# A change to a kernel

A Trainium2 kernel in raw Bass. Each change is traced through the code before it is run; then its result is given, and at the end why.

## The inputs

The reference program's inputs, by name, type and shape:

~~~text
x: float32 [128, 64, 1024]
itok_B_0_7: int32 [128]
itok_B_0_23: int32 [128]
itok_B_3_7: int32 [128]
itok_B_78_3631: int32 [128]
L0_cond_W: float32 [1024, 1024]
L0_cond_Wr: float32 [8, 1024]
L0_cond_A: float32 [8, 16, 1024]
L0_cond_B: float32 [8, 1024, 16]
L1_cond_W: float32 [1024, 1024]
L1_cond_b: float32 [1024]
L1_cond_lora_As: float32 [32, 1024, 16]
L1_cond_lora_Bs: float32 [32, 16, 1024]
L2_cond_weight: float32 [8, 1024, 1024]
L3_cond_log_dt: float32 [64]
L3_cond_C: float32 [64, 64, 2]
L3_cond_log_A_real: float32 [64, 64]
L3_cond_A_imag: float32 [64, 64]
L3_cond_D: float32 [64]
~~~

## The kernel

This version passes the check below. Parts that the changes do not touch are left out, as marked.

~~~python
from contextlib import ExitStack
import concourse.bass as bass
from concourse import mybir
ALU = mybir.AluOpType
ACT = mybir.ActivationFunctionType
AX = mybir.AxisListType
F32 = mybir.dt.float32
F32R = mybir.dt.float32r
I32 = mybir.dt.int32
U32 = mybir.dt.uint32
BF16 = mybir.dt.bfloat16
P = 128
BATCHES, STEPS, D = 128, 64, 1024
KB = D // P
EXPERTS0, RANK = 8, 16
ADAPTERS = 32
ER = EXPERTS0 * RANK
EXPERTS2 = 8
TOK = 512
TILES = BATCHES * STEPS // TOK
TB = TOK // STEPS
SUB = TOK // P
AW = (KB + 1) * RANK
HALF = 512
FW = EXPERTS0 + ER
TW = FW + TB // 2 * RANK
XK = 2
XC = KB // XK
SLOTS = (BATCHES + EXPERTS2) // 2
PLACES = 2 * SLOTS
T_READ, T_WRITE, T_PAR, T_RANK, T_FREE = 0, 144, 288, 360, 432
T_EXPERT, T_COUNT, T_SLOTS = 440, 448, 449
T_WIDTH = 450
FULL = BATCHES // 2
NS = 64
QN, RN = 32, 32
HT = STEPS // TILES
# ... lines 38 to 44 left out
def both(nc, name, shape, ctx):
    return (ctx.enter_context(nc.sbuf_tensor(name + "_hi", shape, F32R)),
            ctx.enter_context(nc.sbuf_tensor(name + "_lo", shape, F32R)))
def raw_under(nc, name, shape):
    size = 4
    for n in shape[1:]:
        size *= n
    return nc.alloc_sbuf_tensor_at(name, shape, F32, offset=nc.sbuf_base - size)
def scope(nc):
    ctx = ExitStack()
    def sb(name, shape, dt=F32):
        return ctx.enter_context(nc.sbuf_tensor(name, shape, dt))
    def ps(name, shape):
        return ctx.enter_context(nc.psum_tensor(name, shape, F32))
    def sem(name):
# ... lines 60 to 76 stand in the diff
        iota_f = sb("iota_f", [P, 144])
        iota_p = sb("iota_p", [P, 1])
        tri = sb("tri", [P, 8, 8])
        eid_i = sb("eid_i", [P, 1], I32)
        eid = sb("eid", [P, 1])
        lang_i = sb("lang_i", [P, BATCHES], I32)
        lang = sb("lang", [P, BATCHES])
        langs = sb("langs", [P, STEPS])
        len_i = sb("len_i", [P, 1], I32)
        oh = sb("oh", [P, 8])
# ... lines 87 to 113 left out
        p_cum = ps("p_cum", [P, HALF])
        p_row = ps("p_row", [P, HALF])
        q_loaded = [sem(f"q_loaded{i}") for i in range(2)]
        s_loaded = [sem(f"s_loaded{i}") for i in range(2)]
        q_diag = sem("q_diag")
        s_diag = sem("s_diag")
        q_hi_ready = sem("q_hi_ready")
        q_ready = sem("q_ready")
        s_hi_ready = sem("s_hi_ready")
        s_ready = sem("s_ready")
# ... lines 124 to 131 stand in the diff
        pool_step = sem("pool_step")
        consts_ready = sem("consts_ready")
        dve_step = sem("dve_step")
        onehot_ready = sem("onehot_ready")
        counted = sem("counted")
        places_ready = sem("places_ready")
        placed = sem("placed")
        decay_rates = sem("decay_rates")
        angles_ready = sem("angles_ready")
        sines_ready = sem("sines_ready")
        with nc.Block() as block:
            @block.sync
            def _(sp):
                def load_s(m, par):
                    sp.wait_ge(s_ready, m + 1)
                    sp.dma_start(s_raw[par][:], io["s0"][bass.ds(m, 1)].rearrange("a p j c -> p (a j) c")
                                 ).then_inc(s_loaded[par], 16)
                load_s(0, 0)
                for j in range(KB):
                    if j >= 2:
                        sp.wait_ge(q_ready, j - 1)
                    sp.dma_start(q_raw[:, j % 2, 0:D], io["w1t"][j]).then_inc(q_loaded[j % 2], 16)
                    sp.dma_start(q_raw[:, j % 2, D:QW], io["a1"][j]).then_inc(q_loaded[j % 2], 16)
# ... lines 155 to 162 left out
                sp.dma_start(ldt[:], io["log_dt"].to_broadcast([P, STEPS])).then_inc(tables_loaded, 16)
                sp.dma_start(lang_i[:], io["lang"].to_broadcast([P, BATCHES])).then_inc(tables_loaded, 16)
                sp.dma_start(eid_i[:], io["expert"]).then_inc(tables_loaded, 16)
                sp.dma_start(len_i[:], io["length"]).then_inc(tables_loaded, 16)
                sp.dma_start(adp_i[:], io["adapter"]).then_inc(tables_loaded, 16)
                sp.dma_start(keep["dskip"][:], io["d"]).then_inc(tables_loaded, 16)
                sp.dma_start(keep["b1"][:], io["b1"]).then_inc(tables_loaded, 16)
                sp.wait_ge(zeros_ready, 1)
                sp.dma_start(io["kpad"][:, 0:P - 1], zrow[:, 0:P - 1]).then_inc(zeros_stored, 16)
                with sp.Fori(1, 4) as i:
# ... lines 173 to 182 stand in the diff
                n = [0]
                def step(ins):
                    n[0] += 1
                    ins.then_inc(pool_step, 1)
                    pool.wait_ge(pool_step, n[0])
                ident = keep["ident"]
                step(pool.memset(ones[:], 1.0))
                step(pool.affine_select(out=keep["ident"][:], in_=ones[:], pattern=[[-1, P]], base=0,
                                        channel_multiplier=1, compare_op=ALU.is_equal, fill=0.0))
                def diag_s(m, par, n):
                    pool.wait_ge(s_loaded[par], 16 * n)
                    blk = s_raw[par][:, bass.ds(m, 1), :].rearrange("p a c -> p (a c)")
# ... lines 195 to 228 left out
                step(pool.affine_select(out=own[:], in_=own[:], pattern=[[-RANK, TB], [0, STEPS]], base=0,
                                   channel_multiplier=1, compare_op=ALU.is_ge, fill=0.0))
                pool.affine_select(out=own[:], in_=own[:], pattern=[[RANK, TB], [0, STEPS]], base=RANK,
                                   channel_multiplier=-1, compare_op=ALU.is_gt, fill=0.0).then_inc(consts_ready, 1)
                with pool.Fori(1, 4) as i:
# ... lines 234 to 236 left out
            def _(act):
                def split_s(m, par, last=False):
# ... lines 239 to 243 left out
                    act.copy(s_parts[par][0][:], s_raw[par][:]).then_inc(s_hi_ready, 1)
                def take_m(m, par, n):
                    act.wait_ge(block_done, m + 2)
                    act.wait_ge(m_stored[par], 16 * n)
                    act.copy(prod[:, par, :], p_g[par][:, 0:D]).then_inc(m_copied, 1)
                    act.wait_ge(m_copied, m + 3)
                    act.dma_start(io["m01"][bass.ds(m, 1)].rearrange("a p c -> p (a c)"), prod[:, par, :]
                                  ).then_inc(m_stored[par], 16)
                act.sem_inc(m_copied, 2)
                act.sem_inc(m_stored[0], 16)
                act.sem_inc(m_stored[1], 16)
                act.wait_ge(s_diag, 1)
                act.copy(s_parts[0][0][:], s_raw[0][:]).then_inc(s_hi_ready, 1)
# ... lines 257 to 259 left out
                for m in range(KB):
# ... lines 261 to 263 left out
                        act.wait_ge(tables_loaded, 16 * TABLES)
                        act.wait_ge(consts_ready, 1)
                        act.activation(sk[:, AR, :], lar[:], ACT.Exp, bias=keep["zero"][:]).then_inc(decay_rates, 1)
                    if m == 2:
                        act.wait_ge(angles_ready, 1)
                        zero = keep["zero"][:]
                        act.activation(sk[:, MAG, :], co[:, DRE, :], ACT.Exp, bias=zero).then_inc(sines_ready, 1)
                        act.activation(sk[:, SI, :], co[:, UF, :], ACT.Sin, bias=zero, scale=TWO_PI
                                       ).then_inc(sines_ready, 1)
# ... lines 273 to 280 stand in the diff
                    dve.wait_ge(s_hi_ready, m + 1)
                    dve.tensor_tensor(s_parts[par][1][:], s_raw[par][:], s_parts[par][0][:], ALU.subtract
                                      ).then_inc(s_ready, 1)
                def take_a(m, par):
                    dve.wait_ge(block_done, m + 2)
                    dst = pa[:, :, bass.ds(m, 1), :].rearrange("p s a r -> p s (a r)")
                    dve.tensor_copy(dst, p_g[par][:, D:QW].rearrange("p (s r) -> p s r", r=RANK)
                                    ).then_inc(a_copied, 1)
                counts = {}
# ... lines 290 to 299 left out
                def batch_experts():
                    step(dve.tensor_copy(eid[:], eid_i[:]))
                    step(dve.tensor_scalar(eid[:], eid[:], 0.0, float(EXPERTS2 - 1), ALU.max, ALU.min))
# ... lines 303 to 316 left out
                def slot_tables():
# ... lines 318 to 350 left out
                    step(dve.tensor_copy(tf[:, T_EXPERT:T_EXPERT + 8], used[:, 2, :]))
                    step(dve.tensor_copy(tf[:, T_COUNT:T_COUNT + 1], used[:, 1, 7:8]))
                    step(dve.tensor_copy(tf[:, T_SLOTS:T_SLOTS + 1], end[0:1, 7:8]))
                    step(dve.tensor_copy(keep["tbl"][:], tf[:]))
                def gate_biases():
                    step(dve.tensor_scalar(keep["adapter"][:], adp_i[:], 0, ADAPTERS - 1, ALU.max, ALU.min))
# ... lines 357 to 439 left out
            def _(pe):
                def product(m, par, first=False):
# ... lines 442 to 444 left out
                    hi, lo = s_parts[par]
                    for j in range(KB):
                        if first:
# ... lines 448 to 455 left out
                product(0, 0, first=True)
                product(1, 1)
                pe.wait_ge(onehot_ready, 1)
                pe.matmul(p_cum[:, 0:8], before[:], oh[:], start=True, stop=True)
                pe.matmul(p_cum[:, 8:16], ones[:], oh[:], start=True, stop=True).then_inc(counted, 1)
                with pe.Fori(1, 4) as i:
                    product(2 * i, 0)
                    product(2 * i + 1, 1)
                pe.wait_ge(places_ready, 1)
                pe.matmul(p_row[0:1, 0:PLACES], iota_p[:], ohp[:], start=True, stop=True)
                pe.matmul(p_row[0:1, PLACES:2 * PLACES], ones[:, 0:1], ohp[:], start=True, stop=True)
# ... lines 467 to 481 stand in the diff
        ba_hi, ba_lo = both(nc, "ba_tile", [P, TB * RANK], ctx)
        w_raw = sb("w_raw", [P, D])
        b_hi, b_lo = both(nc, "b1_tile", [P, D], ctx)
        g_parts = [both(nc, f"g{i}", [P, TOK], ctx) for i in range(2)]
        h1_hi, h1_lo = both(nc, "h1", [P, TOK], ctx)
        ranks0 = sb("ranks0", [P, SUB, FW])
        scratch = ranks0[:].rearrange("p s c -> p (s c)")[:, 0:TOK]
        ranks1_by_token = sb("ranks1_by_token", [P, SUB, P])
        with_lo = sb("with_lo", [P, TW])
        x2_out = sb("x2_out", [P, 2, TOK])
# ... lines 492 to 495 left out
        wt = sb("wt", [P, 5, SUB])
        turns = sb("turns", [P, 3, HT, QN])
        decay = sb("decay", [P, 2, HT, QN])
        whole = scratch[:, 0:3 * HT * QN].rearrange("p (i h q) -> p i h q", i=3, h=HT)
        acoef = turns[:, 1]
        kout = decay[0:QN, 0]
        p_out = [ps(f"p_out{i}", [P, TOK]) for i in range(4)]
        p_tok = [ps(f"p_tok{i}", [P, TOK]) for i in range(2)]
        p_h1 = ps("p_h1", [P, TOK])
# ... lines 505 to 511 stand in the diff
        fixed_ready = sem("fixed_ready")
        m_hi_ready = sem("m_hi_ready")
        m_ready = sem("m_ready")
        zeros_ready = sem("rank_zeros_ready")
        x_hi_ready = sem("x_hi_ready")
        x_ready = sem("x_ready")
        pa_hi_ready = sem("pa_hi_ready")
        pa_ready = sem("pa_ready")
        b_hi_ready = sem("b_hi_ready")
        b_ready = sem("b_ready")
        ranks_done = sem("ranks_done")
        out_done = sem("out_done")
# ... lines 524 to 547 left out
        k_copied = sem("k_copied")
# ... lines 549 to 554 left out
        def x_chunk(par, part, c):
            return x_parts[par][part][:, c * XK:(c + 1) * XK, :]
        def raw_chunk(par, c):
            return x_raw[par][:, c * XK:(c + 1) * XK, :]
        with nc.Block() as block:
            @block.sync
            def _(sp):
                def adapters_of(t):
                    return [sp.value_load(adapter[0:1, bass.ds(t * TB + b, 1)], min_val=0,
                                          max_val=ADAPTERS - 1) for b in range(TB)]
                def load_pa(t, slots):
                    for half in range(2):
                        sp.wait_ge(pa_ready, t * 4 + (2 * half + 2))
                        for b in range(TB // 2):
                            sp.dma_start(pa_raw[:, b, :],
                                         io["pa"][bass.ds(slots[half * TB // 2 + b], 1)].rearrange("a p c -> p (a c)")
                                         ).then_inc(pa_loaded, 16)
                def load_b(t, slots):
                    sp.wait_ge(b_ready, t + 1)
                    for b in range(TB):
                        sp.dma_start(w_raw[b * RANK:(b + 1) * RANK, :],
                                     io["b1r"][bass.ds(slots[b], 1)].rearrange("a r c -> (a r) c")
                                     ).then_inc(b_loaded, 16)
                def load_x(t, par):
                    sp.wait_ge(out_done, t * KB)
                    for c in range(XC):
                        sp.dma_start(raw_chunk(par, c),
                                     io["xt"][bass.ds(t, 1), :, c * XK:(c + 1) * XK, :].rearrange("a p k n -> p (a k) n")
# ... lines 583 to 594 stand in the diff
                    slots = adapters_of(t)
                    load_pa(t, slots)
                    load_x(t, par)
                    load_b(t, slots)
                with sp.Fori(0, TILES // 2 - 1) as i:
# ... lines 600 to 605 stand in the diff
                pool.sem_inc(b_ready, 1)
                def split_pa(t):
                    for half in range(2):
                        pool.wait_ge(pa_loaded, t * (TB * 16) + 16 * (TB // 2) * (half + 1))
                        pool.wait_ge(ranks_done, t + 1)
                        raw = pa_raw[:].rearrange("p b (k r) -> p b k r", r=RANK)
                        hi, lo = [by_token[:, half, :, part, FW:TW].rearrange("p k (b r) -> p b k r", r=RANK)
                                  for part in range(2)]
                        cols = slice(half * TB // 2 * RANK, (half + 1) * TB // 2 * RANK)
                        last_hi, last_lo = [part[:, cols].rearrange("p (b r) -> p b r", r=RANK)
# ... lines 616 to 624 left out
                def split_b(t):
                    pool.wait_ge(b_loaded, 16 * TB * (t + 1))
                    pool.wait_ge(out_done, t * KB + KB)
# ... lines 628 to 631 left out
                def store_k(t):
                    pool.wait_ge(k_ready, t + 1)
                    pool.dma_start(io["kpad"][bass.ds(t * HT, HT), P - 1:P - 1 + D].rearrange(
# ... lines 635 to 639 left out
                with pool.Fori(0, TILES - 1) as t:
# ... lines 641 to 643 left out
                split_b(TILES - 1)
                store_k(TILES - 1)
            @block.scalar
            def _(act):
                def x_hi(t, par, chunks):
                    for c in chunks:
                        act.wait_ge(x_loaded[c], t * 16 + 16)
                        act.copy(x_chunk(par, 0, c), raw_chunk(par, c)).then_inc(x_hi_ready, 1)
# ... lines 652 to 658 left out
                def take(t, o):
                    act.wait_ge(out_done, t * KB + o + KB + 1)
# ... lines 661 to 664 left out
                    act.dma_start(io["x2"][bass.ds(t * TB, TB), :, o, :].rearrange("b p n -> p b n"),
                                  x2_out[:, o % 2, :].rearrange("p (b n) -> p b n", b=TB)
                                  ).then_inc(out_stored[o % 2], 16)
                def waves(t):
                    act.wait_ge(k_phases, t + 1)
                    act.activation(turns[:], turns[:], ACT.Sin, bias=keep["zero"][:], scale=TWO_PI).then_inc(k_waves, 1)
                    act.activation(decay[:], decay[:], ACT.Exp, bias=keep["zero"][:]).then_inc(k_waves, 1)
                def tile(t, par, ahead=True):
                    for o in range(KB):
                        if ahead and o < 2:
                            x_hi(t + 1, 1 - par, range(o * XC // 2, (o + 1) * XC // 2))
# ... lines 676 to 682 stand in the diff
                act.sem_inc(out_stored[1], 16)
                act.wait_ge(fixed_loaded, 32)
                act.copy(fixed[:, :, 0], fixed_raw).then_inc(fixed_hi_ready, 1)
                x_hi(0, 0, range(XC))
                gates(0)
                for n in range(KB + 1):
                    act.wait_ge(m_loaded[n], 16)
                    act.copy(m_hi[:, n, :], m_raw[:, n, :]).then_inc(m_hi_ready, 1)
                with act.Fori(0, TILES // 2 - 1) as i:
                    tile(2 * i, 0)
                    tile(2 * i + 1, 1)
                tile(TILES - 2, 0)
                tile(TILES - 1, 1, ahead=False)
                for n in range(2):
                    act.wait_ge(out_stored[n], 16 * (TILES * KB // 2 + 1))
            @block.vector
            def _(dve):
                def x_lo(t, par):
                    for c in range(XC):
                        dve.wait_ge(x_hi_ready, t * XC + c + 1)
                        dve.tensor_tensor(x_chunk(par, 1, c), raw_chunk(par, c), x_chunk(par, 0, c),
# ... lines 704 to 715 left out
                def gates(t):
# ... lines 717 to 725 left out
                    bias = keep["gate_bias"][:, bass.ds(t * SUB, SUB), :]
# ... lines 727 to 745 left out
                    h0 = ranks0[:, :, 8:FW].rearrange("p s (e r) -> p s e r", r=RANK)
                    step(dve.scalar_tensor_tensor(h0, h0, 2.0, lg[:, 2, :, :, None].to_broadcast([P, SUB, 8, RANK]),
# ... lines 748 to 762 left out
                def ranks1(t):
                    dve.wait_ge(ranks_done, t + 2)
                    dve.wait_ge(out_done, t * KB + KB)
# ... lines 766 to 770 left out
                def k_angles(t):
                    co = keep["co"][:, :, bass.ds(t * HT, HT)]
# ... lines 773 to 789 left out
                def k_tables(t):
                    co = keep["co"][:, :, bass.ds(t * HT, HT)]
                    dve.wait_ge(k_waves, 2 * t + 2)
                    for i in range(3):
                        dve.tensor_tensor(turns[:, i], turns[:, i], decay[:, min(i, 1)], ALU.mult
                                          ).then_inc(k_parts, 1)
                    dve.wait_ge(k_parts, t * 5 + 3)
                    for i, part in ((1, CR), (2, CI)):
                        dve.tensor_tensor(turns[:, i], turns[:, i], co[:, part, :, None].to_broadcast(wide),
                                          ALU.mult).then_inc(k_parts, 1)
                    dve.wait_ge(k_parts, t * 5 + 5)
                    dve.tensor_tensor(acoef, turns[:, 1], turns[:, 2], ALU.add).then_inc(k_coefs, 1)
                def k_take(t):
                    dve.wait_ge(k_done, t + 1)
                    dve.tensor_copy(kout, p_gt[0:QN, 0:HT * RN].rearrange(
                        "q (h r) -> q h r", r=RN)).then_inc(k_copied, 1)
                    dve.wait_ge(k_copied, t + 1)
                    dve.tensor_tensor(kout[0:1, :, 0], kout[0:1, :, 0], keep["dskip"][:, bass.ds(t * HT, HT)],
                                      ALU.add).then_inc(k_ready, 1)
                def tile(t, par, ahead=True):
                    ranks1(t)
# ... lines 811 to 823 stand in the diff
                dve.tensor_tensor(fixed[:, :, 1], fixed_raw, fixed[:, :, 0], ALU.subtract
                                  ).then_inc(fixed_ready, 1)
                x_lo(0, 0)
                dve.wait_ge(zeros_ready, 1)
                take_tokens(0)
                gates(0)
                gated(0, 0)
                for n in range(KB + 1):
                    dve.wait_ge(m_hi_ready, n + 1)
                    dve.tensor_tensor(m_lo[:, n, :], m_raw[:, n, :], m_hi[:, n, :], ALU.subtract
                                      ).then_inc(m_ready, 1)
                with dve.Fori(0, TILES // 2 - 1) as i:
                    tile(2 * i, 0)
                    tile(2 * i + 1, 1)
                tile(TILES - 2, 0)
                tile(TILES - 1, 1, ahead=False)
            @block.tensor
            def _(pe):
                def three(out, w_hi, w_lo, v_hi, v_lo, start=False, stop=False):
                    pe.matmul(out, w_hi, v_hi, start=start, stop=False)
                    pe.matmul(out, w_hi, v_lo, start=False, stop=False)
                    return pe.matmul(out, w_lo, v_hi, start=False, stop=stop)
                def first_products(t, par):
                    x_hi, x_lo = x_parts[par]
                    pe.wait_ge(x_ready, t * XC + XC)
# ... lines 849 to 862 left out
                def turn_ranks(t):
                    pe.wait_ge(tok_taken, t * (2 * SUB) + (2 * SUB + 4))
                    for s in range(SUB):
                        pe.matmul(p_h1[:, s * P:(s + 1) * P], ranks1_by_token[:, s, :], keep["ident"][:],
                                  start=(s == 0), stop=False)
                def kernel_rows(t):
                    pe.wait_ge(k_coefs, t + 1)
                    pe.sem_inc(pe_passed, 1)
                    for h in range(HT):
                        last = pe.matmul(p_gt[0:QN, h * RN:(h + 1) * RN], acoef[:, h, :], turns[:, 0, h, :],
                                         start=True, stop=True)
                    last.then_inc(k_done, 1)
                def turn_gates(t, first=False):
                    pe.wait_ge(gexp_ready, t + 1)
                    if not first:
                        pe.wait_ge(k_copied, t)
                    for s in range(SUB):
                        last = pe.transpose(p_gt[:, s * P:(s + 1) * P], ranks0[:, s, 8:FW], keep["ident"][:])
                    last.then_inc(gates_turned, 1)
                def last_ranks(t, par):
                    pe.wait_ge(g_ready, t + 1)
                    three(p_h1[:], ba_hi[:], ba_lo[:], g_parts[par][0][:], g_parts[par][1][:],
                          stop=True).then_inc(ranks_done, 1)
                def tile(t, par, ahead=True):
                    x_hi, x_lo = x_parts[par]
# ... lines 888 to 901 stand in the diff
                        for k in range(KB):
                            three(out, m_hi[:, k, cols], m_lo[:, k, cols], x_hi[:, k, :], x_lo[:, k, :],
                                  start=(k == 0))
                        three(out, m_hi[:, KB, cols], m_lo[:, KB, cols], g_parts[par][0][:], g_parts[par][1][:])
                        if o == 0:
                            pe.wait_ge(h1_ready, t + 1)
                            pe.wait_ge(b_ready, t + 2)
                        three(out, b_hi[:, cols], b_lo[:, cols], h1_hi[:], h1_lo[:], stop=True
                              ).then_inc(out_done, 1)
                pe.sem_inc(out_done, KB)
                pe.sem_inc(ranks_done, 1)
                pe.wait_ge(fixed_ready, 1)
                first_products(0, 0)
                turn_ranks(0)
                turn_gates(0, first=True)
                last_ranks(0, 0)
                pe.wait_ge(m_ready, KB + 1)
                with pe.Fori(0, TILES // 2 - 1) as i:
                    tile(2 * i, 0)
# ... lines 921 to 937 stand in the diff
        w_diag = sem("w2_diag")
        w_hi_ready = sem("w2_hi_ready")
        w_ready = sem("w2_ready")
        w_chunk = sem("w2_chunk")
        x_loaded = [sem(f"x2_loaded{i}") for i in range(2)]
        x_hi_ready = sem("x2_hi_ready")
        x_ready = sem("x2_ready")
        pool_passed = sem("pool_passed2")
        slot_done = sem("slot_done")
        left_copied = sem("left_copied")
# ... lines 948 to 954 stand in the diff
            @block.sync
            def _(sp):
                def load(s, par):
                    a, b = [sp.value_load(tbl[0:1, bass.ds(s * 2 + (T_READ + n), 1)], min_val=0,
                                          max_val=BATCHES - 1) for n in range(2)]
                    sp.wait_ge(x_ready, s + 1)
                    for n, batch in enumerate((a, b)):
# ... lines 962 to 974 stand in the diff
                for s in range(FULL + 2, SLOTS):
                    with sp.If(taken > s):
                        load(s, s % 2)
            @block.gpsimd
            def _(pool):
                def expert(u, par):
                    e = pool.value_load(tbl[0:1, bass.ds(u + T_EXPERT, 1)], min_val=0, max_val=EXPERTS2 - 1)
                    free = pool.value_load(tbl[0:1, bass.ds(u + T_FREE, 1)], min_val=1, max_val=SLOTS + 1)
                    def load(k):
                        pool.wait_ge(w_chunk, u * KB + k + 1)
                        pool.dma_start(w_raw[:, k % 4, :],
                                       io["w2t"][bass.ds(e, 1), k].rearrange("a p c -> p (a c)")
                                       ).then_inc(w_loaded[k % 4], 16)
                    for k in range(4):
                        load(k)
                    pool.wait_ge(slot_done, free)
                    for k in range(KB):
# ... lines 992 to 997 left out
                        pool.tensor_scalar(w_hi[:, par, k, :], raw, 1.0, 0.0, ALU.mult, ALU.add
                                           ).then_inc(w_hi_ready, 1)
                        pool.wait_ge(w_hi_ready, u * KB + (k + 1 - KB))
                        pool.tensor_tensor(w_lo[:, par, k, :], raw, w_hi[:, par, k, :], ALU.subtract
                                           ).then_inc(w_chunk, 1)
                        if k + 4 < KB:
                            load(k + 4)
                pool.sem_inc(w_chunk, 4)
                count = pool.value_load(tbl[0:1, T_COUNT:T_COUNT + 1], min_val=1, max_val=EXPERTS2)
                for k in range(KB):
                    pool.wait_ge(first_loaded[k], 16)
                    diag = first_raw[k][:, k * P:(k + 1) * P]
# ... lines 1010 to 1012 left out
                with pool.Fori(1, EXPERTS2 // 2) as i:
# ... lines 1014 to 1017 left out
            def _(act):
                def x_hi(s, par, n):
                    act.wait_ge(x_loaded[par], n * 32)
                    act.wait_ge(slot_done, s)
                    act.copy(x_parts[par][0][:].rearrange("p k (b n) -> p b k n", b=2), x_raw[:, par]
                             ).then_inc(x_hi_ready, 1)
                def take(s, par, n):
                    a, b = [act.value_load(tbl[0:1, bass.ds(s * 2 + (T_WRITE + m), 1)], min_val=0,
                                           max_val=PLACES - 1) for m in range(2)]
# ... lines 1027 to 1031 left out
                    for m, batch in enumerate((a, b)):
                        act.dma_start(io["x3"][bass.ds(batch, 1)].rearrange("a t c -> (a t) c"),
# ... lines 1034 to 1037 left out
                act.wait_ge(x_loaded[0], 32)
                act.copy(x_parts[0][0][:].rearrange("p k (b n) -> p b k n", b=2), x_raw[:, 0]
                         ).then_inc(x_hi_ready, 1)
                for k in range(KB):
                    act.wait_ge(first_diag, k + 1)
                    act.copy(w_hi[:, 0, k, :], first_raw[k]).then_inc(first_hi, 1)
                with act.Fori(0, FULL // 2) as i:
# ... lines 1045 to 1048 left out
                x_hi(FULL + 1, 1, FULL // 2 + 1)
                for n in range(2):
                    act.wait_ge(stored[n], 32 * (FULL // 2 + 1))
                taken = slots_taken(act)
                for s in range(FULL, SLOTS):
                    with act.If(taken > s):
                        if s >= FULL + 2:
# ... lines 1056 to 1059 left out
            def _(dve):
                def x_lo(s, par):
                    dve.wait_ge(x_hi_ready, s + 1)
                    hi, lo = [part[:].rearrange("p k (b n) -> p b k n", b=2) for part in x_parts[par]]
                    dve.tensor_tensor(lo, x_raw[:, par], hi, ALU.subtract).then_inc(x_ready, 1)
                def take(s, par, n):
                    dve.wait_ge(slot_done, s + 2)
                    dve.wait_ge(stored[par], n * 32)
                    dve.tensor_copy(x3_out[:, par, HALF:D], p_out[par][:, HALF:D]).then_inc(right_copied, 1)
# ... lines 1069 to 1071 left out
                for k in range(KB):
                    dve.wait_ge(first_hi, k + 1)
                    dve.tensor_tensor(w_lo[:, 0, k, :], first_raw[k], w_hi[:, 0, k, :], ALU.subtract
                                      ).then_inc(w_chunk, 1)
                with dve.Fori(0, FULL // 2) as i:
# ... lines 1077 to 1080 left out
                x_lo(FULL + 1, 1)
                taken = slots_taken(dve)
                for s in range(FULL, SLOTS):
                    with dve.If(taken > s):
                        if s >= FULL + 2:
# ... lines 1086 to 1088 left out
            def _(pe):
                def slot(s, par):
                    wpar = pe.value_load(tbl[0:1, bass.ds(s + T_PAR, 1)], min_val=0, max_val=1)
                    rank = pe.value_load(tbl[0:1, bass.ds(s + T_RANK, 1)], min_val=0, max_val=EXPERTS2 - 1)
# ... lines 1093 to 1095 left out
                    x_hi, x_lo = x_parts[par]
                    for n in range(2):
                        out = p_out[par][:, n * HALF:(n + 1) * HALF]
                        cols = slice(n * HALF, (n + 1) * HALF)
                        for k in range(KB):
                            if n == 0:
                                pe.wait_ge(w_chunk, rank * KB + (k + 5))
                            hi = w_hi[:, bass.ds(wpar, 1), k, cols].rearrange("p a c -> p (a c)")
                            lo = w_lo[:, bass.ds(wpar, 1), k, cols].rearrange("p a c -> p (a c)")
# ... lines 1105 to 1109 left out
                with pe.Fori(0, FULL // 2) as i:
# ... lines 1111 to 1113 left out
                for s in range(FULL, SLOTS):
                    with pe.If(taken > s):
                        slot(s, s % 2)
def layer3_phase(nc, keep, io):
    ctx, sb, ps, sem = scope(nc)
    with ctx:
        t_raw = sb("t_raw", [P, 2, D])
        t_parts = [both(nc, f"t{i}", [P, D], ctx) for i in range(2)]
        x_raw = sb("x3_raw", [P, 4, D])
        u_parts = [both(nc, f"u{i}", [P, KB, P], ctx) for i in range(2)]
        masked = sb("masked", [P, 2, D])
        out_sb = sb("out_sb", [P, 2, D])
        iota_l = sb("iota_l", [P, D])
        mask = sb("mask", [P, D])
        p_u = [ps(f"p_u{i}", [P, KB * P]) for i in range(2)]
        p_y = [ps(f"p_y{i}", [P, D]) for i in range(2)]
        t_loaded = [sem(f"t_loaded{i}") for i in range(2)]
        x_loaded = [sem(f"x3_loaded{i}") for i in range(4)]
# ... lines 1132 to 1143 left out
        with nc.Block() as block:
            @block.sync
            def _(sp):
                def load(h, t_slot, x_slot):
                    sp.wait_ge(out_ready, h + 1)
                    sp.dma_start(x_raw[:, x_slot, :],
                                 io["x3"][0:BATCHES, bass.ds(h, 1), :].rearrange("b a c -> b (a c)")
                                 ).then_inc(x_loaded[x_slot], 16)
                    sp.wait_ge(t_ready, h + 1)
                    sp.dma_start(t_raw[:, t_slot, :],
                                 io["toeplitz"][bass.ds(h, 1)].rearrange("a p c -> p (a c)")
                                 ).then_inc(t_loaded[t_slot], 16)
                with sp.Fori(0, STEPS // 4) as i:
                    for n in range(4):
                        load(4 * i + n, n % 2, n)
            @block.gpsimd
            def _(pool):
                pool.iota(iota_l[:], [[1, D]], base=0, channel_multiplier=0,
# ... lines 1162 to 1171 left out
                with pool.Fori(0, STEPS // 2) as i:
# ... lines 1173 to 1175 left out
            def _(act):
# ... lines 1177 to 1181 left out
                def store(h, par):
                    act.wait_ge(out_ready, h + 5)
                    act.dma_start(io["out"][:, bass.ds(h, 1), :].rearrange("b a c -> b (a c)"),
# ... lines 1185 to 1188 left out
                with act.Fori(0, STEPS // 2 - 1) as i:
# ... lines 1190 to 1199 left out
            def _(dve):
# ... lines 1201 to 1205 left out
                def finish(h, par, x_slot, n):
# ... lines 1207 to 1210 left out
                    x3 = x_raw[:, x_slot, :].rearrange("p (k c) -> p k c", c=P)[:, :, ::-1]
# ... lines 1212 to 1222 left out
                with dve.Fori(0, STEPS // 4 - 1) as i:
# ... lines 1224 to 1232 left out
            def _(pe):
                def turn(h, par, x_slot, n):
                    pe.wait_ge(x_loaded[x_slot], 16 * n)
                    pe.wait_ge(u_ready, h + 1)
                    for k in range(KB):
                        last = pe.transpose(p_u[par][:, k * P:(k + 1) * P], x_raw[:, x_slot, k * P:(k + 1) * P],
                                            keep["ident"][:])
                    last.then_inc(turned, 1)
                def convolve(h, par):
# ... lines 1242 to 1246 left out
                    for k in range(KB):
                        for w, t in ((u_hi, t_hi), (u_hi, t_lo), (u_lo, t_hi)):
                            for bank in range(k * P // HALF, D // HALF):
                                lo, hi = max(k * P, bank * HALF), (bank + 1) * HALF
                                first = k == 0 and w is u_hi and t is t_hi
                                done = (k + 1) * P == hi if k >= KB // 2 else (bank == 0 and k == KB // 2 - 1)
                                last = pe.matmul(p_y[par][:, lo:hi], w[:, k, :], t[:, lo - k * P:hi - k * P],
                                                 start=first, stop=done and w is u_lo)
# ... lines 1255 to 1257 left out
                with pe.Fori(0, STEPS // 4 - 1) as i:
# ... lines 1259 to 1266 left out
def bass_cond_resid(nc, io, phases=5):
    ctx = ExitStack()
    with ctx:
        def sb(name, shape, dt=F32):
            return ctx.enter_context(nc.sbuf_tensor(name, shape, dt))
        keep = {
            "ident": sb("ident", [P, P]),
            "anti": sb("anti", [P, P]),
            "iota8": sb("iota8", [P, 8]),
            "own2": sb("own2", [P, TB, STEPS], BF16),
            "gate_bias": sb("gate_bias", [P, STEPS, 8], BF16),
            "b1": sb("b1", [P, KB]),
            "length": sb("length", [P, 1]),
            "zero": sb("zero", [P, 1]),
            "adapter": sb("adapter", [1, BATCHES], I32),
            "tbl": sb("tbl", [1, T_WIDTH], I32),
            "co": sb("co", [P, 4, STEPS]),
            "lq": sb("lq", [P, 2, QN]),
# ... lines 1285 to 1295 stand in the diff
    import numpy as np
    import concourse.bacc as bacc
    from concourse.bass_utils import run_bass_kernel_spmd
    a = {name: np.asarray(value) for name, value in inputs.items()}
    arrays = {
        "xt": a["x"].reshape(TILES, TOK, KB, P).transpose(0, 3, 2, 1),
        "lang": a["itok_B_0_7"].reshape(1, BATCHES),
        "adapter": a["itok_B_0_23"].reshape(1, BATCHES),
        "expert": a["itok_B_3_7"].reshape(BATCHES, 1),
# ... lines 1305 to 1311 left out
        "w1t": a["L1_cond_W"].T.reshape(KB, P, D),
        "b1": a["L1_cond_b"].reshape(KB, P).T,
        "a1": a["L1_cond_lora_As"].transpose(1, 0, 2).reshape(KB, P, ADAPTERS * RANK),
        "b1r": a["L1_cond_lora_Bs"],
        "w2t": a["L2_cond_weight"].transpose(0, 2, 1).reshape(EXPERTS2, KB, P, KB, P)[..., ::-1]
        .reshape(EXPERTS2, KB, P, D),
# ... lines 1318 to 1325 left out
    io = {name: nc.dram_tensor(name + "_dram", value.shape, mybir.dt.from_np(value.dtype), kind="ExternalInput").ap()
          for name, value in arrays.items()}
    io["out"] = nc.dram_tensor("out_dram", (BATCHES, STEPS, D), F32, kind="ExternalOutput").ap()
    for name, shape in (("m01", (KB + 1, P, D)), ("pa", (ADAPTERS, P, AW)), ("x2", (BATCHES, P, KB, STEPS)),
                        ("x3", (PLACES, STEPS, D)), ("kpad", (STEPS, KROW))):
        io[name] = nc.dram_tensor(name + "_dram", shape, F32, kind="Internal").ap()
    k = io["kpad"]
    io["toeplitz"] = bass.AP(tensor=k.tensor, offset=0, ap=[[KROW, STEPS], [1, P], [1, D]])
# ... lines 1334 to 1336 left out
~~~

## The check

Each version is built for the chip and then run in the instruction-level simulator with its race detector on. The run must end, and the outputs must be finite and agree with the reference within bounds. A version can fail by a data race, a semaphore race, a deadlock, NaN or inf, wrong values, a read of memory that it has not written, or a refusal by the build. The simulator fills memory that was never written with NaN and refuses most reads of bytes that still belong to an earlier tile.

## Change 1, to the kernel above

~~~diff
--- before.py
+++ after.py
@@ -60,17 +60,17 @@
         return ctx.enter_context(nc.semaphore(name))
     return ctx, sb, ps, sem
 TABLES = 15
-def products_phase(nc, keep, io):
+def products_phase(nc, keep, across, io):
     ctx, sb, ps, sem = scope(nc)
     QW = D + ADAPTERS * RANK
     NCH = QW // HALF
     with ctx:
+        s_parts = [both(nc, f"s{i}", [P, KB, P], ctx) for i in range(2)]
+        pa = sb("pa", [P, ADAPTERS, KB + 1, RANK])
+        prod = sb("prod", [P, 2, D])
         q_hi, q_lo = both(nc, "q", [P, KB, QW], ctx)
         q_raw = sb("q_raw", [P, 2, QW])
         s_raw = [sb(f"s_raw{i}", [P, KB, P]) for i in range(2)]
-        s_parts = [both(nc, f"s{i}", [P, KB, P], ctx) for i in range(2)]
-        prod = sb("prod", [P, 2, D])
-        pa = sb("pa", [P, ADAPTERS, KB + 1, RANK])
         ones = sb("ones", [P, P])
         before = sb("before", [P, P])
         zrow = sb("zrow", [STEPS, P])
@@ -124,8 +124,7 @@
         block_done = sem("block_done")
         m_copied = sem("m_copied")
         a_copied = sem("a_copied")
-        m_stored = [sem(f"m_stored{i}") for i in range(2)]
-        a_stored = sem("a_stored")
+        m_stored, a_stored = across["m_stored"], across["a_stored"]
         tables_loaded = sem("tables_loaded")
         zeros_ready = sem("zeros_ready")
         zeros_stored = sem("zeros_stored")
@@ -173,10 +172,12 @@
                     load_s(2 * i, 0)
                     load_s(2 * i + 1, 1)
                 load_s(8, 0)
+                for c in range(XC):
+                    sp.dma_start(across["x0_raw"][:, c * XK:(c + 1) * XK, :],
+                                 io["xt"][0, :, c * XK:(c + 1) * XK, :]).then_inc(across["x_loaded"][c], 16)
                 sp.wait_ge(a_copied, 2 + KB + 1)
                 sp.dma_start(io["pa"].rearrange("s p c -> p s c"), pa[:].rearrange("p s k r -> p s (k r)")
                              ).then_inc(a_stored, 16)
-                sp.wait_ge(a_stored, 16)
                 sp.wait_ge(zeros_stored, 16)
             @block.gpsimd
             def _(pool):
@@ -273,8 +274,6 @@
                         act.activation(sk[:, SH, :], co[:, UF, :], ACT.Sin, bias=zero, scale=TWO_PI / 2
                                        ).then_inc(sines_ready, 1)
                 take_m(8, 0, 5)
-                act.wait_ge(m_stored[0], 16 * 6)
-                act.wait_ge(m_stored[1], 16 * 5)
             @block.vector
             def _(dve):
                 def rest_s(m, par):
@@ -467,15 +466,14 @@
                 pe.matmul(p_row[0:1, 2 * PLACES:3 * PLACES], ones[:, 0:1], ltp[:], start=True,
                           stop=True).then_inc(placed, 1)
                 product(8, 0)
-def layers01_phase(nc, keep, io):
+def layers01_phase(nc, keep, across, io):
     ctx, sb, ps, sem = scope(nc)
     with ctx:
+        x_parts = [(sb("x0_hi", [P, KB, TOK], F32R), across["x0_lo"])]
         m_hi, m_lo = both(nc, "m01", [P, KB + 1, D], ctx)
         m_raw = raw_under(nc, "m01_raw", [P, KB + 1, D])
-        x_parts, x_raw = [], []
-        for i in range(2):
-            x_parts.append(both(nc, f"x{i}", [P, KB, TOK], ctx))
-            x_raw.append(raw_under(nc, f"x{i}_raw", [P, KB, TOK]))
+        x_parts.append(both(nc, "x1", [P, KB, TOK], ctx))
+        x_raw = [across["x0_raw"], raw_under(nc, "x1_raw", [P, KB, TOK])]
         by_token = sb("by_token", [P, 2, KB, 2, TW], F32R)
         by_token_raw = raw_under(nc, "by_token_raw", [P, 2, KB, 2, TW])
         pa_raw = sb("pa_raw", [P, TB // 2, AW])
@@ -505,7 +503,7 @@
         p_gt = ps("p_gt", [P, TOK])
         fixed_loaded = sem("fixed_loaded")
         m_loaded = [sem(f"m_loaded{n}") for n in range(KB + 1)]
-        x_loaded = [sem(f"x_loaded{i}") for i in range(XC)]
+        x_loaded = across["x_loaded"]
         pa_loaded = sem("pa_loaded")
         b_loaded = sem("b_loaded")
         fixed_hi_ready = sem("fixed_hi_ready")
@@ -583,12 +581,12 @@
                                      ).then_inc(x_loaded[c], 16)
                 for half in range(2):
                     sp.dma_start(by_token_raw[:, half, :, 1, 0:FW], io["fixed"]).then_inc(fixed_loaded, 16)
-                for c in range(XC):
-                    sp.dma_start(raw_chunk(0, c), io["xt"][0, :, c * XK:(c + 1) * XK, :]
-                                 ).then_inc(x_loaded[c], 16)
                 slots = adapters_of(0)
+                sp.wait_ge(across["a_stored"], 16)
                 load_pa(0, slots)
                 load_b(0, slots)
+                sp.wait_ge(across["m_stored"][0], 16 * 6)
+                sp.wait_ge(across["m_stored"][1], 16 * 5)
                 for n in range(KB + 1):
                     sp.dma_start(m_raw[:, n, :], io["m01"][n]).then_inc(m_loaded[n], 16)
                 def ahead(t, par):
@@ -600,6 +598,11 @@
                     ahead(2 * i + 1, 1)
                     ahead(2 * i + 2, 0)
                 ahead(TILES - 1, 1)
+                sp.wait_ge(out_done, TILES * KB)
+                first = sp.value_load(keep["tbl"][0:1, T_EXPERT:T_EXPERT + 1], min_val=0, max_val=EXPERTS2 - 1)
+                for k in range(KB):
+                    sp.dma_start(across["w2_raw"][:, k, :], io["w2t"][bass.ds(first, 1), k].rearrange("a p c -> p (a c)")
+                                 ).then_inc(across["w2_loaded"][k], 16)
             @block.gpsimd
             def _(pool):
                 pool.sem_inc(pa_ready, 2)
@@ -676,7 +679,7 @@
                         if ahead and o == 3:
                             gates(t + 1)
                         take(t, o)
-                        if o == 1:
+                        if o == 3:
                             waves(t)
                 act.sem_inc(out_copied, 4)
                 act.sem_inc(out_stored[0], 16)
@@ -811,13 +814,13 @@
                     k_angles(t)
                     if ahead:
                         x_lo(t + 1, 1 - par)
-                    k_tables(t)
                     if ahead:
                         take_tokens(t + 1)
                         gates(t + 1)
-                    k_take(t)
+                    k_tables(t)
                     if ahead:
                         gated(t + 1, 1 - par)
+                    k_take(t)
                 dve.sem_inc(tok_taken, 4)
                 dve.memset(ranks1_by_token[:], 0.0).then_inc(zeros_ready, 1)
                 dve.wait_ge(fixed_hi_ready, 1)
@@ -888,14 +891,14 @@
                     for o in range(KB):
                         if ahead and o == 3:
                             first_products(t + 1, 1 - par)
-                        if o == 4:
-                            kernel_rows(t)
-                            if ahead:
-                                turn_ranks(t + 1)
+                        if ahead and o == 4:
+                            turn_ranks(t + 1)
                         if ahead and o == 5:
                             turn_gates(t + 1)
                         if ahead and o == 7:
                             last_ranks(t + 1, 1 - par)
+                        if o == 7:
+                            kernel_rows(t)
                         cols = slice(o * P, (o + 1) * P)
                         out = p_out[o % 4][:]
                         pe.wait_ge(out_copied, t * KB + o + 1)
@@ -921,17 +924,17 @@
                     tile(2 * i + 1, 1)
                 tile(TILES - 2, 0)
                 tile(TILES - 1, 1, ahead=False)
-def layer2_phase(nc, keep, io):
+def layer2_phase(nc, keep, across, io):
     ctx, sb, ps, sem = scope(nc)
     with ctx:
-        w_hi, w_lo = both(nc, "w2", [P, 2, KB, D], ctx)
-        first_raw_all = raw_under(nc, "w2_first_raw", [P, 2, KB, D])
+        w_lo = sb("w2_lo", [P, 2, KB, D], F32R)
+        w_hi = sb("w2_hi", [P, 2, KB, D], F32R)
         w_raw = sb("w2_raw", [P, 4, D])
         x_raw = sb("x2_raw", [P, 2, 2, KB, STEPS])
         x_parts = [both(nc, f"x2_{i}", [P, KB, P], ctx) for i in range(2)]
         x3_out = sb("x3_out", [P, 2, D])
         p_out = [ps(f"p_x3_{i}", [P, 2 * HALF]) for i in range(4)]
-        first_loaded = [sem(f"first_loaded{k}") for k in range(KB)]
+        first_loaded = across["w2_loaded"]
         first_diag = sem("first_diag")
         first_hi = sem("first_hi")
         w_loaded = [sem(f"w2_loaded{i}") for i in range(4)]
@@ -948,7 +951,7 @@
         right_copied = sem("right_copied")
         stored = [sem(f"x3_stored{i}") for i in range(2)]
         tbl = keep["tbl"]
-        first_raw = [first_raw_all[:, 0, k, :] for k in range(KB)]
+        first_raw = [across["w2_raw"][:, k, :] for k in range(KB)]
         def slots_taken(engine):
             return engine.value_load(tbl[0:1, T_SLOTS:T_SLOTS + 1], min_val=FULL, max_val=SLOTS)
         with nc.Block() as block:
@@ -962,13 +965,7 @@
                         sp.dma_start(x_raw[:, par, n].rearrange("p k n -> p (k n)"),
                                      io["x2"][bass.ds(batch, 1)].rearrange("a p k n -> p (a k n)")
                                      ).then_inc(x_loaded[par], 16)
-                load(0, 0)
-                first = sp.value_load(tbl[0:1, T_EXPERT:T_EXPERT + 1], min_val=0, max_val=EXPERTS2 - 1)
-                for k in range(KB):
-                    sp.dma_start(first_raw[k], io["w2t"][bass.ds(first, 1), k].rearrange("a p c -> p (a c)")
-                                 ).then_inc(first_loaded[k], 16)
-                load(1, 1)
-                with sp.Fori(1, FULL // 2 + 1) as i:
+                with sp.Fori(0, FULL // 2 + 1) as i:
                     load(2 * i, 0)
                     load(2 * i + 1, 1)
                 taken = slots_taken(sp)
@@ -1285,11 +1282,21 @@
             "off": sb("off", [P, 3]),
             "dskip": sb("dskip", [1, STEPS]),
         }
-        products_phase(nc, keep, io)
-        if phases > 2:
-            layers01_phase(nc, keep, io)
+        across = {
+            "a_stored": ctx.enter_context(nc.semaphore("a_stored")),
+            "m_stored": [ctx.enter_context(nc.semaphore(f"m_stored{i}")) for i in range(2)],
+            "x_loaded": [ctx.enter_context(nc.semaphore(f"x_loaded{i}")) for i in range(XC)],
+            "w2_loaded": [ctx.enter_context(nc.semaphore(f"first_w2_loaded{k}")) for k in range(KB)],
+            "w2_raw": nc.alloc_sbuf_tensor_at("first_w2_raw", [P, KB, D], F32, offset=nc.sbuf_base),
+        }
+        with nc.sbuf_tensor("x0_lo", [P, KB, TOK], F32R) as x0_lo:
+            across["x0_lo"] = x0_lo
+            across["x0_raw"] = raw_under(nc, "x0_raw", [P, KB, TOK])
+            products_phase(nc, keep, across, io)
+            if phases > 2:
+                layers01_phase(nc, keep, across, io)
         if phases > 3:
-            layer2_phase(nc, keep, io)
+            layer2_phase(nc, keep, across, io)
         if phases > 4:
             layer3_phase(nc, keep, io)
 def kernel(**inputs):
~~~

### Trace

1. Hunks in order.
 - Products allocations: `s_parts`, `pa`, `prod` move ahead of `q_hi`; the phase takes `across`.
 - `m_stored`, `a_stored` come from `across`.
 - SP in products: four loads of `across["x0_raw"]` on `x_loaded[c]`; the wait on `a_stored` goes.
 - Activation in products: two end waits on `m_stored` go.
 - Layers01 allocations: `x0_hi` first, `x0_lo` and `x0_raw` from `across`; `x_loaded` from `across`.
 - SP in layers01: x0 loads go, waits on `a_stored` and `m_stored` arrive; at the end eight `w2_raw` loads after `out_done`.
 - Activation `tile`: `waves(t)` moves from o == 1 to o == 3.
 - Vector `tile`: `k_tables` moves behind `gates(t + 1)`, `k_take` behind `gated(t + 1)`.
 - PE `tile`: `kernel_rows(t)` moves from o == 4 to o == 7, behind `last_ranks`.
 - Layer2: `w_lo` before `w_hi`; `first_raw` is `across["w2_raw"]`; the SP loop starts at 0.
 - Top level: `across` is built; `x0_lo` lives over the first two phases.

2. Byte map, with B as `nc.sbuf_base` after `keep`. `x0_lo` is 8*512*4 = 16384 bytes, B..B+16K, and `x0_raw` lies on the same bytes. In products, `s_parts` takes 4*4096 bytes, B+16K..B+32K; `pa` 18432 bytes to B+50K; `prod` 8192 bytes to B+58K; then q. Does the early x0 load hit anything live in products? No printed buffer of that phase has bytes below B+16K, so nothing else touches its destination.

3. In layers01, `x0_hi` is B+16K..B+32K, `m_hi` B+32K..B+68K, `m_lo` and `m_raw` B+68K..B+104K. The removed waits protected `pa` and `prod`, which are DMA sources that may still be in flight. Both now lie under `m_hi`. Its writer is `act.copy(m_hi[:, n, :], ...)`, after `m_loaded[n]`, and those DMAs are issued after `sp.wait_ge(across["a_stored"], 16)` and the two `m_stored` waits. The counts: parity 0 has credit 16 plus five stores, 96 = 16*6; parity 1 has 16 plus four stores, 80 = 16*5. The DRAM reads of `m01` and `pa` stand behind the same full counts, which the Trainium skill's DMA page gives as the sign that all data has landed.

4. `x_loaded[c]` gets 16 from the products load and 16 per later tile; Activation waits for `t * 16 + 16`, so tile 0 needs 16 and tile 15 needs 256. The thresholds match one load per tile.

5. The `w2_raw` prefetch covers B..B+32K, which is `x0_lo` and `x0_hi`. TILES = 16, so the wait is for 128. `out_done` has credit 8, so 128 means tiles 0..14 are complete. Tile 14 is the last on parity 0, tile 15 reads x1, and `first_products(15, 1)` also reads x1. The bytes are free. In layer2 `w_lo` starts at B, so `first_raw[k]` equals `w_lo[:, 0, k]`, as the old raw view did.

6. Layer2 SP: `load(0, 0)` and `load(1, 1)` ran before the loop; now `Fori(0, 33)` makes the same loads 0..65 with the same waits. Space: layers01 and layer2 keep their totals; products grows by 16 KiB, but its lines 87 to 113 are left out, so no total can be formed.

7. Now the order in the tile loop. Tile t = 0 on Activation: x_hi(1) at o = 0 and 1, `gates(1)` and then take 3 at o = 3, then `waves(0)`. `take(0, 3)` needs out_done 0 + 3 + 8 + 1 = 12, that is o = 3 on PE. PE at o = 3 needs out_copied 4, the credit. So `waves(0)` can be reached once PE has finished o = 3, provided `gates(1)` gets its input from Vector.

8. Vector in tile 0: `ranks1(0)`, `k_angles(0)`, `x_lo(1)`, `take_tokens(1)`, `gates(1)`, `k_tables(0)`, `gated(1, 1)`, `k_take(0)`. `take_tokens(1)` is fed by `first_products(1, 1)` at o == 3 on PE; `k_tables(0)` waits for k_waves 2, from step 7. Both are reachable. The coefficients come out with `k_coefs` = 1, so `kernel_rows(0)` could run if PE reached it.

9. PE in tile 0: o = 3 `first_products(1, 1)`, o = 4 `turn_ranks(1)`, o = 5 `turn_gates(1)`, o = 7 `last_ranks(1, 1)` and only then `kernel_rows(0)`. The body of `turn_gates` stands in no hunk, so it is unchanged:
 `if not first:` / `pe.wait_ge(k_copied, t)`.
 Called with t + 1 = 1, it waits for k_copied >= 1. Who raises it? The printed increment is `.then_inc(k_copied, 1)` in `k_take`. The first is in `k_take(0)`, behind `dve.wait_ge(k_done, t + 1)`, that is k_done >= 1. `k_done` comes from `last.then_inc(k_done, 1)` in `kernel_rows(0)`, at o == 7 of the same PE stream.

10. Could `k_copied` carry a credit? `k_take` follows its own copy with `dve.wait_ge(k_copied, t + 1)`, before an add that reads `kout`. For t = 0 this is 1, exactly its own increment, so the count starts at 0; a credit would empty that wait. No printed line adds one. In the old order `kernel_rows(0)` at o == 4 came before `turn_gates(1)` at o == 5, so the old threshold could be met.

11. The cycle: PE stands at `turn_gates(1)` in o = 5 and never issues `kernel_rows(0)`. Vector cannot go on either: `gated(1, 1)` comes before `k_take(0)`, and its input is the turned gates in `p_gt` (its own wait lines are left out). Even if Vector passed that point, k_done would still be 0. No timing resolves this, because the PE wait precedes in program order the matmuls that lead to its increment. Pool's `store_k(0)` waits on k_ready and Activation's later takes on out_done, so they stop too.

12. Weighing: memory reuse, moved DMA waits and the prefetches close in steps 2 to 6. Products space stays open, a mere possibility. The stop at the unchanged `k_copied` threshold follows on every schedule in the first loop trip, before any layer-1 tile finishes. The forecast is a deadlock: PE should wait at `turn_gates(1)` for a copy of rows that it has yet to compute.

Verdict before the run: it deadlocks (chance of passing: 4 in 100).

### Result

The version deadlocked.

~~~text
DeadlockException: Deadlock detected!
simulate(): machine quiescent with 16 timeline(s) still parked — deadlock:
  Core 0: PE waits for DVE, DVE waits for PE.
  The program has branches, so an instruction said to be still to come may never run.
  Core 0: PE is stuck at I-3568 (Matmult, kernel.py:883): k_copied (Sem191) is 0 and must be >= 1. DVE I-2839 (TensorCopy, kernel.py:807) would add 1, but comes 2 instructions after I-2835, where DVE is stuck; 3 more instructions would add to it.
  Core 0: DVE is stuck at I-2835 (TensorCopy, kernel.py:762): gates_turned (Sem175) is 1 and must be >= 2. PE I-3571 (Matmult, kernel.py:883) would add 1, but comes 3 instructions af
~~~

## Trying a fix

Steps 9 to 11 found it: PE waits for `k_copied` 1 with 0; DVE waits for `gates_turned` 2 with 1; the message is cut. With `kernel_rows` moved to o == 7, `turn_gates(t)` must await only `k_take(t - 2)`, so count t - 1, keeping the new order.

~~~diff
--- before.py
+++ after.py
@@ -879,5 +879,5 @@
                     pe.wait_ge(gexp_ready, t + 1)
                     if not first:
-                        pe.wait_ge(k_copied, t)
+                        pe.wait_ge(k_copied, t + (-1))
                     for s in range(SUB):
                         last = pe.transpose(p_gt[:, s * P:(s + 1) * P], ranks0[:, s, 8:FW], keep["ident"][:])
~~~

The first call now waits for 0; later ones wait for the copy of the last rows written to `p_gt`. `last_ranks` stands before `kernel_rows`, and its `g_ready` wait likely covers the reads in `gated`. Tile 15 is ordered by `k_take(14)` before `k_coefs` 16. The remaining risks are the products space, and a race or second stop that this deadlock hid. They are judged smaller than the evidence for the repair. Chance of passing: 82 in 100.

The patched version passed the check.

The run confirms that awaiting one copy fewer ends the cycle; the patched version was not run on a chip. It cures the fault and gives up no part of the change. "The first call now waits for 0" is false: `turn_gates(0, first=True)` skips the wait, and `turn_gates(1)` waits for 0. No run shows that the wait is still needed. The `g_ready` cover was guessed from left-out lines. Restoring `kernel_rows` to o == 4 and `k_take` before `gated` (not run) would undo a part.

## Why change 1 failed

The rule is that a wait can never be met if it stands, in one stream, before the work that leads to an increment it needs; it comes from the code and the message. Before the change, `kernel_rows(t)` at o == 4 preceded `turn_gates(t + 1)` at o == 5, and `k_take(t)` preceded `gated(t + 1, ...)`, so the wait could be met. A chip would hang on the same two waits (not run).

The trace in hindsight. The forecast was right. Steps 9 to 11 decided it, and the message confirms the no-credit argument of step 10. Step 11 inferred Vector's stop from order, with the wait lines of `gated` left out; the message confirms it. Step 8 also rested on the left-out body of `take_tokens`, and step 3 on the left-out calls of `take_m`. The open doubt of step 6, products space, is settled: the build reached simulation, and the patched version passed. The memory reuse and moved waits of steps 2 to 5 are in the patched version, though no run tested them alone.

To carry over. When a producer is moved later in an engine's stream, recheck each wait between its old and new place, in code the diff leaves alone too, for increments that follow from that producer.
